# A change to a kernel

A Trainium2 kernel in raw Bass. Each change is traced through the code before it is run; then its result is given, and at the end why.

## The inputs

From the reference program:

~~~python
kernel_name = 'mk_flamingo_gated_d4_seqx_r8_5b54b5'
~~~

The reference program's inputs, by name, type and shape:

~~~text
x: float32 [32, 128, 128]
ctx_2048: float32 [32, 128, 256]
itok_Bx1_68_817: int32 [32, 1]
mask_BxS2_ik0: int32 [32, 128]
mask_BxS2_if0: int32 [32, 128]
g_xattn: float32 [4]
g_ffn: float32 [4]
L0_xattn_b: float32 [128]
L0_ffn_w1_w: float32 [512, 128]
L0_ffn_w1_s: float32 [512]
L0_ffn_w2_w: float32 [512, 128]
L0_ffn_w2_s: float32 [512]
L0_ffn_h1_w: float32 [512, 512]
L0_ffn_h1_s: float32 [512]
L0_ffn_h2_w: float32 [512, 512]
L0_ffn_h2_s: float32 [512]
L0_ffn_w3_w: float32 [128, 512]
L0_ffn_w3_s: float32 [128]
L1_xattn_w_qkv: float32 [384, 128]
L1_xattn_w_proj: float32 [128, 128]
L1_xattn_b_proj: float32 [128]
L1_ffn_g1: float32 [128]
L1_ffn_g2: float32 [128]
L1_ffn_w_down: float32 [128, 64]
L1_ffn_wq: float32 [64, 64]
L1_ffn_wk: float32 [64, 64]
L1_ffn_wv: float32 [64, 64]
L1_ffn_w_up: float32 [64, 128]
L1_ffn_router_w: float32 [128, 8]
L1_ffn_w1: float32 [8, 128, 256]
L1_ffn_w2: float32 [8, 256, 128]
L1_ffn_w3: float32 [8, 128, 256]
L2_xattn_b: float32 [1]
L2_ffn_gamma: float32 [128]
L2_ffn_beta: float32 [128]
L2_ffn_Wg: float32 [8, 128]
L2_ffn_bg: float32 [8]
L2_ffn_W1: float32 [8, 512, 128]
L2_ffn_b1: float32 [8, 512]
L2_ffn_W2: float32 [8, 128, 512]
L2_ffn_b2: float32 [8, 128]
L3_xattn_W_in: float32 [128, 128]
L3_xattn_b_in: float32 [128]
L3_xattn_g_res: float32 [128]
L3_xattn_g_init: float32 [256]
L3_ffn_w_gate: float32 [512, 128]
L3_ffn_w_up: float32 [512, 128]
L3_ffn_w_down: float32 [128, 512]
~~~

## The kernel

This version passes the check below. Parts that the changes do not touch are left out, as marked.

~~~python
from contextlib import ExitStack
import numpy as np
import concourse.bass as bass
from concourse import mybir
F32 = mybir.dt.float32
BF16 = mybir.dt.bfloat16
I32 = mybir.dt.int32
ALU = mybir.AluOpType
ACT = mybir.ActivationFunctionType
AX = mybir.AxisListType
# ... lines 11 to 17 stand in the diff
        ("gamma", 1), ("beta", 1), ("g_res", 1), ("b1", 32))
SMALL = (("w_qkvT", 128, 384), ("w_projT", 128, 128), ("w_down", 128, 64), ("wqk", 64, 128), ("wqk_sw", 64, 128), ("wv", 64, 64),
         ("w_up", 64, 128), ("router_w", 128, 8), ("WgT", 128, 8), ("W_inT", 128, 128))
CST = {}
def by_place(n, d):
    return np.arange(n * d).reshape(n, d).T.reshape(-1)
def const_block():
    f = np.float32
    j = np.arange(128)[:, None]
    t = np.arange(128)[None, :]
    parts = []
    def put(name, a):
        CST[name] = (sum(p.shape[1] for p in parts), a.shape[1])
        parts.append(np.ascontiguousarray(a, f))
# ... lines 32 to 34 left out
    dt = f(-np.log(-np.expm1(logp)))
    a = f(np.exp(-dt))
    put("toep", np.where(t >= j, np.power(np.float64(a), np.maximum(t - j, 0)), 0.0))
    put("iota_t", np.broadcast_to(t, (128, 128)))
# ... lines 39 to 47 left out
    place = np.concatenate([by_place(16, 4), 64 + by_place(16, 4)])
# ... lines 49 to 54 left out
    return np.concatenate(parts, axis=1), float(f(dt * f(np.exp(logp))) / dt)
class Queues:
    def __init__(self, nc, ctx):
# ... lines 58 to 61 left out
        self.sem = {n: ctx.enter_context(nc.semaphore("done_" + n)) for n in self.names}
# ... lines 63 to 65 left out
    def put(self, eng, fn, waits, inc=True):
        self.list[eng].append((fn, tuple(w for w in waits if w is not None), (self.sem[eng], 1) if inc else None))
        if inc:
            self.count[eng] += 1
        return (self.sem[eng], self.count[eng])
    def dma(self, name, out, in_, waits=(), eng="sp", **kw):
        if name not in self.dsem:
            self.dsem[name] = self.ctx.enter_context(self.nc.semaphore("dma_" + name))
            self.dcount[name] = 0
        self.dcount[name] += 16
        self.list[eng].append((lambda e: e.dma_start(out, in_, **kw), tuple(w for w in waits if w is not None),
                               (self.dsem[name], 16)))
        return (self.dsem[name], self.dcount[name])
    def emit(self, eng, handle):
        seen = {}
        for fn, waits, inc in self.list[eng]:
            for s, v in waits:
# ... lines 83 to 88 left out
def build(nc, io, out, cu, stop=99):
    ctx = ExitStack()
    with ctx:
        Q = Queues(nc, ctx)
        def sb(name, shape, dt=F32):
            return ctx.enter_context(nc.sbuf_tensor(name, shape, dt))
        def dve(fn, *w, inc=True):
            return Q.put("dve", fn, w, inc)
        def act(fn, *w):
            return Q.put("act", fn, w)
        def pool(fn, *w):
            return Q.put("pool", fn, (*w, (Q.sem["pool"], Q.count["pool"])))
        def pe(fn, *w, inc=False):
            return Q.put("pe", fn, w, inc)
        PSB = [ctx.enter_context(nc.psum_tensor(f"psb{i}", [128, 512], F32)) for i in (0, 1)]
# ... lines 104 to 106 left out
        PSB = [b[:, :] for b in PSB]
        bank_free = [None] * 8
# ... lines 109 to 113 left out
        X = sb("X", [128, B, D])
        U = sb("U", [128, B, D])
        WB = sb("WB", [128, 6144])
        WS = sb("WS", [128, 1216])
        Q8 = sb("Q8", [128, 3, 4096], BF16)
        K8 = sb("K8", [128, 3, 4096], BF16)
        KS = sb("KS", [128, 3, 4096], BF16)
        HB = sb("HB", [128, 8, 512])
        AT = sb("AT", [128, 2, 512])
        TT = K8[:, :, :].rearrange("p a b -> p (a b)").bitcast(F32)
# ... lines 124 to 131 left out
        trib = sb("trib", [128, 128], BF16)
        bias = sb("bias", [128, 2, 32])
        biasc = sb("biasc", [128, 2, 96], BF16)
# ... lines 135 to 143 stand in the diff
        r32 = sb("r32", [128, 2, 256])
        comp = sb("comp", [128, 4, 3 * 256], BF16)
        vraw = sb("vraw", [128, 3, 256])
        VA = sb("VA", [128, 4, 2 * 144])
        VS = sb("VS", [128, 4, 2 * 144])
        mneg = sb("mneg", [128, 4, 16])
        mres = sb("mres", [128, 16])
        mcb = sb("mcb", [128, 2, 48], BF16)
        mT = sb("mT", [48, 2, 128], BF16)
        rec = sb("rec", [128, 2, 16])
        otmp = sb("otmp", [128, 2, 128])
        oT = sb("oT", [128, 2, 128])
        LG = sb("LG", [128, B, 8])
        GT = sb("GT", [128, B, 8])
        OE = sb("OE", [128, 2, 512])
        def scratch(name, n=128):
            return nc.dram_tensor(name, [NP, 6, n, 256], BF16, kind="Internal").ap()
        sc_k = scratch("sc_k")
        sc_q = [scratch(f"sc_q{i}") for i in range(4)]
        sc_s = scratch("sc_s")
        sc_f = [scratch(f"sc_f{i}", 64) for i in range(2)]
        sp_free = [None, None]
        k_in = {}
        k_raw = {}
        def k_load(p):
            k_raw[p] = Q.dma(f"kin{p % 2}", sp32[:, p % 2, :], io["kT"][:, 256 * p:256 * p + 256], (sp_free[p % 2],))
        cut = (0, 4, 16, 32)
        t_x = []
        def x_load(i):
            t = Q.dma(f"x{i}", X[:, cut[i]:cut[i + 1], :], io["x"][cut[i]:cut[i + 1]].rearrange("b t d -> t b d"))
# ... lines 174 to 189 left out
        def col(name, i=0):
            return cols[:, col_at[name] + i:col_at[name] + i + 1]
# ... lines 192 to 220 left out
        def clear(put, tile, ones):
            t = []
            for p in range(3):
                t1 = put(lambda e, p=p: e.memset(tile[0:96, p, :], 0.0))
                if ones:
                    t1 = put(lambda e, p=p: e.memset(tile[96:128, p, :], 1.0))
                t.append(t1)
            return t
        t_z = [clear(dve, Q8, False), clear(dve, K8, True)]
        t_ones = pool(lambda e: e.memset(VA[:, :, :], 1.0))
        t_ones = pool(lambda e: e.memset(VS[:, :, :], 1.0))
        t_z.append([None] * 3)
        t = dve(lambda e: e.tensor_copy(btmp[:, :], ints[:, 0, :]), t_i)
        t = dve(lambda e: e.tensor_scalar(btmp[:, :], btmp[:, :], C("iota_p"), -1.0, ALU.is_gt, ALU.add), t, t_cst)
        t = dve(lambda e: e.tensor_scalar(bias[:, 0, :], btmp[:, :], 1e12, col("L0_xattn_b"), ALU.mult, ALU.add), t, t_cols)
        t = dve(lambda e: e.tensor_copy(btmp[:, :], ints[:, 1, :]), t)
        t = dve(lambda e: e.tensor_scalar(btmp[:, :], btmp[:, :], -1.0, 1e30, ALU.add, ALU.mult), t)
        t_bias = dve(lambda e: e.tensor_scalar(bias[:, 1, :], btmp[:, :], col("L2_b"), None, ALU.add), t, t_cols)
        t = t_bias
        for i in range(2):
            b3 = biasc[:, i, :].rearrange("p (c b) -> p c b", c=3)
            t = dve(lambda e, i=i, b3=b3: e.tensor_copy(b3[:, 0, :], bias[:, i, :]), t)
            t = dve(lambda e, i=i, b3=b3: e.tensor_tensor(btmp[:, :], bias[:, i, :], b3[:, 0, :], ALU.subtract), t)
            t = dve(lambda e, i=i, b3=b3: e.tensor_copy(b3[:, 1, :], btmp[:, :]), t)
            t = dve(lambda e, i=i, b3=b3: e.tensor_tensor(b3[:, 2, :], btmp[:, :], b3[:, 1, :], ALU.subtract), t)
            tp = pe(lambda e, i=i: e.transpose(PSB[7].bitcast(BF16)[0:96, 128 * i:128 * i + 128], biasc[:, i, :], identb[:, :]),
                    t, t_idb, bank_free[7], inc=True)
# ... lines 248 to 257 stand in the diff
            for j in range(n):
                t = dve(lambda e, j=j: e.bn_aggr(mv[:, k, j, :], st[:, k, j, :]), t)
            m, v = mv[:, k, 0:n, 0:1], mv[:, k, 0:n, 1:2]
            r0, r1 = rs[:, k, 0:n, 0:1], rs[:, k, 0:n, 1:2]
            if rms:
                t = pool(lambda e: e.tensor_tensor(r0, m, m, ALU.mult), t)
                t = pool(lambda e: e.tensor_tensor(r0, r0, v, ALU.add), t)
                t = pool(lambda e: e.tensor_scalar(r0, r0, eps, None, ALU.add), t)
# ... lines 266 to 279 stand in the diff
            dst = xT[:, k, 0:128 * n] if dst is None else dst
            for j in range(n):
                tp = pe(lambda e, j=j: e.transpose(PSB[bank][:, 128 * j:128 * j + 128], xn[:, k, 128 * j:128 * j + 128],
                                                   C("ident")), t, bank_free[bank], t_cst, inc=(j == n - 1))
            xn_free[k] = tp
            s = 1.0 if scale is None else scale
            bz = 0.0 if bcol is None else bcol
            f = ACT.Identity if bcol is not None else ACT.Copy
            ta = act(lambda e: e.activation(dst, PSB[bank][:, 0:128 * n], f, bias=bz, scale=s), tp, xT_free[k], dst_free, t_cols)
            bank_free[bank] = ta
            return ta
        r32_free = [None, None]
        def split(src, dst, t, free, which):
            eng = (pool, dve)[which]
            r = r32[:, which, :]
            t = eng(lambda e: e.tensor_copy(dst[:, 0, :], src), t, free)
            t = eng(lambda e: e.tensor_tensor(r, src, dst[:, 0, :], ALU.subtract), t, r32_free[which])
            t_src = t
            t = eng(lambda e: e.tensor_copy(dst[:, 1, :], r), t)
            t = eng(lambda e: e.tensor_tensor(dst[:, 2, :], r, dst[:, 1, :], ALU.subtract), t)
# ... lines 300 to 303 left out
        def split_out(src, t, dests, p, which=0):
            k = comp_turn[0] % 4
            comp_turn[0] += 1
            dst = comp[:, k, :].rearrange("p (c t) -> p c t", c=3)
            t_src, t = split(src, dst, t, comp_free[k], which)
            tds = []
            for kind, lo, n, sc in dests:
                for c, (at_, m) in enumerate(((0, 3), (3, 2), (5, 1))):
                    if kind == "q":
                        a = dst[lo:lo + n, 0:m, :]
                    else:
                        a = dst[lo:lo + n, c:c + 1, :].broadcast_to([n, m, 256])
# ... lines 316 to 328 stand in the diff
                k_load(p + 2)
        x_tok = dict(enumerate(t_x))
        u_tok = {}
        q8_free = t_z[0]
        k8_free = t_z[1]
        ks_free = t_z[2]
        va_free = [t_ones] * 4
        vs_free = [t_ones] * 4
        vr_free = [None] * 3
        pt_free = [None] * 8
        mn_free = [None] * 4
        mcb_free = [None] * 2
        mres_free = [None]
        mT_free = [None] * 2
        rec_free = [None] * 2
        oe_free = [None] * 2
        side = []
        slot_no = [0]
        misc_turn = [0]
        def soon(fn, delay=2):
            side.append((slot_no[0] + delay, fn))
        def run_side(n):
            for _ in range(n):
                for i, (at_, fn) in enumerate(side):
                    if at_ <= slot_no[0]:
                        side.pop(i)
                        fn()
                        break
        def misc():
# ... lines 358 to 363 stand in the diff
            RQ = 96
            per_s = 4 // nkb
            n_s = H // per_s
            n_st = (H // 4) * nkb
            prepped = {}
# ... lines 369 to 372 left out
            for bk in (4, 5):
                bank_free[bk] = dve(lambda e, bk=bk: e.memset(PSB[bk], 0.0), bank_free[bk])
# ... lines 375 to 381 stand in the diff
                w = [bank_free[bank], *prepped[p]["qk"]]
                extra = bias_i is not None or causal
                for hh in range(per_s):
                    h = i * per_s + hh
                    for kb in range(nkb):
                        o = PSB[bank][:, 128 * (hh * nkb + kb):128 * (hh * nkb + kb) + 128]
                        last = hh == per_s - 1 and kb == nkb - 1
                        t = pe(lambda e, o=o, h=h, kb=kb, st_=(hh == 0 and kb == 0), sp_=not extra: e.matmul(
                            o, head(Q8, p, b2, h, RQ), head(tiles[kb], p, b2, h, RQ), start=st_, stop=sp_,
                            skip_group_check=True), *w, inc=last and not extra)
# ... lines 392 to 400 left out
                tr = dve(lambda e: e.tensor_reduce(mneg[:, b % 4, i * per_s:(i + 1) * per_s],
                                                   PSB[bank].rearrange("p (h k) -> p h k", h=per_s), AX.X, ALU.max, negate=True),
                         t, mn_free[b % 4])
                bank_free[bank] = tr
                if i == n_s - 1:
                    k = b % 2
                    c3 = mcb[:, k, 0:3 * H].rearrange("p (c h) -> p c h", c=3)
                    mn = mneg[:, b % 4, 0:H]
                    t1 = pool(lambda e: e.tensor_copy(c3[:, 0, :], mn), tr, mcb_free[k])
                    t1 = pool(lambda e: e.tensor_tensor(mres[:, 0:H], mn, c3[:, 0, :], ALU.subtract), t1, mres_free[0])
                    mn_free[b % 4] = t1
                    t1 = pool(lambda e: e.tensor_copy(c3[:, 1, :], mres[:, 0:H]), t1)
                    t1 = pool(lambda e: e.tensor_tensor(c3[:, 2, :], mres[:, 0:H], c3[:, 1, :], ALU.subtract), t1)
                    mres_free[0] = t1
                    chain[b] = t1
                    soon(lambda: m_turn(b), 3)
            def m_turn(b):
                p, b2 = divmod(b, 2)
                k = b % 2
                mb = misc()
                o = PSB[mb].bitcast(BF16)[0:3 * H, 0:128]
                t = pe(lambda e: e.transpose(o, mcb[:, k, 0:3 * H], identb[:, :]), chain[b], t_idb, bank_free[mb], inc=True)
# ... lines 423 to 431 stand in the diff
                p, b2 = divmod(b, 2)
                G, kb = divmod(i, nkb)
# ... lines 434 to 437 left out
                for hh in range(4):
                    h = 4 * G + hh
                    o = PSB[bk][:, 128 * hh:128 * hh + 128]
                    t = pe(lambda e, o=o, h=h, hh=hh: e.matmul(o, head(tiles[kb], p, b2, h, 99), head(Q8, p, b2, h, 99),
# ... lines 442 to 448 left out
                bz = 0.0 if bias_i is None else bias[:, bias_i, b:b + 1]
                slot = n % 8
# ... lines 451 to 461 stand in the diff
                b, G, kb, slot, te = u
                got.setdefault((b, G), []).append((kb, slot, te))
                if kb != nkb - 1:
                    return
                p, b2 = divmod(b, 2)
                k = b % 2
                bk = 4 + k
                blocks = got.pop((b, G))
                w = [x[2] for x in blocks] + [*prepped[p]["v"]]
                if G == 0:
                    w.append(bank_free[bk])
                for kb_, slot_, _ in blocks:
                    for hh in range(4):
                        h = 4 * G + hh
                        o = PSB[bk][32 * hh:32 * hh + vd + 1, 128 * G:128 * G + 128]
                        t = pe(lambda e, o=o, h=h, hh=hh, kb_=kb_, slot_=slot_: e.matmul(
                            o, vh(vts[kb_], p, b2)[:, h, :], HB[:, slot_, 128 * hh:128 * hh + 128],
# ... lines 479 to 481 left out
                if G == H // 4 - 1:
                    if b2 == 1:
                        pv_done.add(p)
                        if ctx_kb:
                            va_free[p % 4] = t
                        if self_kb:
                            vs_free[p % 4] = t
                    te = act(lambda e: e.activation(OE[:, k, 0:32 * H], PSB[bk][:, 0:32 * H], ACT.Copy), t, oe_free[k])
                    bank_free[bk] = te
                    soon(lambda: pv_turn(b, te), 2)
            def pv_turn(b, te):
                k = b % 2
                mb = misc()
                for G in range(H // 4):
                    t = pe(lambda e, G=G: e.transpose(PSB[mb][:, 128 * G:128 * G + 128], OE[:, k, 128 * G:128 * G + 128], C("ident")),
                           te, bank_free[mb], inc=(G == H // 4 - 1))
                oe_free[k] = t
                o3 = PSB[mb][:, 0:32 * H].rearrange("p (h d) -> p h d", h=H)
                t = dve(lambda e: e.reciprocal(rec[:, k, 0:H], o3[:, :, vd]), t, rec_free[k])
                t = dve(lambda e: e.tensor_tensor(otmp[:, k, 0:H * vd].rearrange("p (h d) -> p h d", h=H), o3[:, :, 0:vd],
                                                  rec[:, k, 0:H].unsqueeze(2).broadcast_to([128, H, vd]), ALU.mult), t)
                bank_free[mb] = t
# ... lines 504 to 520 stand in the diff
                    tasks.append([lambda i=i: s_unit(tstep, i) for i in range(n_s)])
# ... lines 522 to 533 stand in the diff
                        pv_wait.append(r[1])
                        if len(pv_wait) > PVLAG:
# ... lines 536 to 557 stand in the diff
            return a.rearrange("p (h d) -> p h d", h=16)
        def heads_in(a):
# ... lines 560 to 582 stand in the diff
                t = dve(lambda e: e.scalar_tensor_tensor(out=X[:, b, :], in0=otmp[:, k, :], scalar=tg[:, gi:gi + 1], in1=X[:, b, :],
                                                         op0=ALU.mult, op1=ALU.add), t, t_tg, x_tok[b])
                x_tok[b] = t
# ... lines 586 to 591 left out
        def group_T(g, src, waits, rms=False, scale=None, bcol=None, dst=None, dst_free=None):
            k = g % 2
            t = norm(src, 4, (*waits, xn_free[k]), lambda j: xn[:, k, 128 * j:128 * j + 128], rms=rms)
            return turned(k, 4, bank(), t, scale=scale, bcol=bcol, dst=dst, dst_free=dst_free)
        def xg(g):
            return [x_tok[4 * g + j] for j in range(4)]
        soon(load_weights, 12)
        attention(16, 8, 8, [0], [], prep_ctx(sc_q[0], 8, True), finish_add(0), bias_i=0)
        def y_turn(src, t, free, g):
            bt = bank()
            for j in range(4):
                t = pe(lambda e, j=j: e.transpose(PSB[bt][:, 128 * j:128 * j + 128], src[:, 128 * j:128 * j + 128], C("ident")), t,
# ... lines 604 to 606 left out
        def ffn0():
# ... lines 608 to 619 left out
            def up(g):
# ... lines 621 to 623 left out
                for m in range(4):
                    ba, bb = bank(), bank()
                    ta = pe(lambda e, m=m, ba=ba: e.matmul(PSB[ba], wb["w1T"][:, 128 * m:128 * m + 128], xT[:, k, :], start=True, stop=True),
                            xt[g], bank_free[ba], *t_wb, inc=True)
                    tb = pe(lambda e, m=m, bb=bb: e.matmul(PSB[bb], wb["w2T"][:, 128 * m:128 * m + 128], xT[:, k, :], start=True, stop=True),
# ... lines 629 to 637 left out
            def mix(g, back):
                k = g % 2
                src, dst = space[k][back], space[k][1 - back]
# ... lines 641 to 695 left out
            ks_free[:] = clear(lambda fn: dve(fn, t), KS, True)
# ... lines 697 to 699 left out
        def v_out(bank, p, H, dh, t):
            dst = VS[:, p % 4, 0:2 * H * (dh + 1)].rearrange("p (n d) -> p n d", d=dh + 1)
            t = act(lambda e: e.activation(dst[:, :, 0:dh], PSB[bank][:, 0:2 * H * dh].rearrange("p (n d) -> p n d", d=dh), ACT.Copy),
                    t, vs_free[p % 4])
# ... lines 704 to 727 stand in the diff
                    t = pe(lambda e, j=j: e.matmul(PSB[mb][:, 128 * j:128 * j + 128], xT[:, k, 128 * j:128 * j + 128],
                                                   wsm["w_qkvT"][:, 256:384], start=True, stop=True), got["T"], bank_free[mb], inc=(j == 1))
# ... lines 730 to 740 stand in the diff
                    mb = misc()
                    tp = pe(lambda e: e.transpose(PSB[mb][0:n, 0:128], otmp[:, k, 0:n], C("ident")), t, bank_free[mb], inc=True)
                    rec_free[k] = tp
                    ta = act(lambda e: e.activation(oT[0:n, k, :], PSB[mb][0:n, 0:128], ACT.Copy), tp, oT_free[k])
                    bank_free[mb] = ta
                    def mul():
                        mb = misc()
                        tm = pe(lambda e: e.matmul(PSB[mb][:, 0:128], oT[0:n, k, :], wsm[wname], start=True, stop=True), ta, t_ws,
# ... lines 749 to 751 left out
                    soon(mul)
                soon(turn)
            return finish
        ptmp_free = [None] * 2
        def end_x1(b, k, t, mb):
            t = dve(lambda e: e.tensor_tensor(AT[:, 0, 128 * k:128 * k + 128], PSB[mb][:, 0:128], rows[:, 1, :], ALU.add), t, t_row1,
                    ptmp_free[k])
            bank_free[mb] = t
            t = dve(lambda e: e.scalar_tensor_tensor(out=X[:, b, :], in0=AT[:, 0, 128 * k:128 * k + 128], scalar=tg[:, 1:2], in1=X[:, b, :],
                                                     op0=ALU.mult, op1=ALU.add), t, x_tok[b], t_tg)
            x_tok[b] = ptmp_free[k] = t
        if stop >= 3:
            attention(16, 8, 8, [0], [0], prep_x1, finish_mm(128, "w_projT", end_x1))
        t_m = None
        def load_moe1(t):
# ... lines 767 to 782 stand in the diff
                       bank_free[mb], inc=True)
                xT_free[k] = t
                got["c"] = bank_free[mb] = act(lambda e: e.activation(sp32[0:64, k, :], PSB[mb][0:64, 0:256], ACT.Copy), t, sp_free[k])
            def qk():
                mb = misc()
                c = sp32[0:64, k, :]
                pe(lambda e: e.matmul(PSB[mb][:, 0:256], wsm["wqk"], c, start=True, stop=True), got["c"], bank_free[mb])
                t = pe(lambda e: e.matmul(PSB[mb][:, 256:512], wsm["wqk_sw"], c, start=True, stop=True), inc=True)
                P = PSB[mb].rearrange("p (a b t) -> p a b t", a=2, b=2)
                o = [AT[:, 0, 256 * i:256 * i + 256] for i in range(2)]
                o3 = [x.rearrange("p (b t) -> p b t", b=2) for x in o]
                t1 = dve(lambda e: e.tensor_tensor(o3[0], P[:, 0], C("cos").unsqueeze(1).broadcast_to([128, 2, 128]), ALU.mult), t, ptmp_free[0])
# ... lines 795 to 801 stand in the diff
                    t = pe(lambda e, j=j: e.matmul(PSB[mb][:, 64 * j:64 * j + 64], sp32[0:64, k, 128 * j:128 * j + 128], wsm["wv"],
                                                   start=True, stop=True), bank_free[mb], inc=(j == 1))
# ... lines 804 to 813 stand in the diff
        def set_ones(d):
            for q in range(4):
                for vt, fr in ((VA, va_free), (VS, vs_free)):
                    fr[q] = pool(lambda e, vt=vt, q=q: e.memset(vt[:, q, :], 1.0), fr[q])
        def moe_front(g, rms, wname, scale, bcol, eps_row=None, first=None):
            dst = TT[:, 512 * g:512 * g + 512]
            t = group_T(g, U[:, 4 * g:4 * g + 4, :], [u_tok[4 * g + j] for j in range(4)], rms=rms, scale=scale, bcol=bcol,
                        dst=dst, dst_free=first)
# ... lines 822 to 825 left out
            P = PSB[ba][:, 0:32].rearrange("p (b e) -> p b e", b=4)
# ... lines 827 to 878 left out
        def moe_back(g, ex, hid, w2, t_hid, hid_free, y_tok):
# ... lines 880 to 892 left out
            ta = act(lambda e: e.activation(OE[:, i, :], PSB[bg], ACT.Copy), tg_, tmp_free[i])
# ... lines 894 to 938 left out
        if stop >= 4:
# ... lines 940 to 948 left out
            def up1(g, ex):
                hid, th = [], []
                for c in range(2):
# ... lines 952 to 954 left out
                    ta = pe(lambda e, o=o, ba=ba: e.matmul(PSB[ba], WB[:, o:o + 128], TT[:, 512 * g:512 * g + 512], start=True, stop=True),
                            t_m, tt, bank_free[ba], inc=True)
                    tb = pe(lambda e, o=o, bb=bb: e.matmul(PSB[bb], WB[:, 2048 + o:2048 + o + 128], TT[:, 512 * g:512 * g + 512],
                                                           start=True, stop=True), bank_free[bb], inc=True)
                    t = act(lambda e, ba=ba, c=c: e.activation(AT[:, c, :], PSB[ba], ACT.Silu), ta, at_free[c])
                    bank_free[ba] = t
                    t = dve(lambda e, bb=bb, c=c, slot=slot: e.tensor_tensor(HB[:, slot, :], PSB[bb], AT[:, c, :], ALU.mult), t, tb,
                            chunk_free[slot])
                    bank_free[bb] = at_free[c] = t
                    hid.append(HB[:, slot, :])
                    th.append(t)
# ... lines 966 to 969 left out
            moe(5, up1, 2, lambda x, c: WB[:, 4096 + 256 * x + 128 * c:4096 + 256 * x + 128 * c + 128], None, t_gate)
        if stop >= 5:
# ... lines 972 to 978 stand in the diff
        rows2 = sb("rows2", [128, 8])
        b2 = sb("b2", [8, 128])
        if stop >= 6:
            t_rows2 = Q.dma("rows2", rows2[:, :], io["bg"].rearrange("(a n) -> a n", a=1).broadcast_to([128, 8]))
            t_b2 = Q.dma("b2", b2[:, :], io["b2"])
            W1 = Q8[:, :, :].rearrange("p a b -> p (a b)").bitcast(F32)
            W2 = KS[:, :, :].rearrange("p a b -> p (a b)").bitcast(F32)
            t_w1 = Q.dma("w1", W1[:, 0:4096], io["W1T"], tuple(q8_free))
            k8w = list(k8_free)
            for g in range(NG):
                t = norm(X[:, 4 * g:4 * g + 4, :], 4, xg(g), lambda j, g=g: U[:, 4 * g + j, :])
                for j in range(4):
                    u_tok[4 * g + j] = t
                tt, tl = moe_front(g, False, "WgT", col("gamma"), col("beta"), eps_row=rows2[:, :], first=t if g else k8w[0])
            t_gate = gate_split(gates(tl, 1e-8, pt_free), comp_free)
            chunk_free = [t_gate] * 8
            gT = sp32[0:8, :, :].rearrange("p a b -> p (a b)")
# ... lines 996 to 1008 left out
            def up2(g, ex):
                hid, th = [], []
                for c in range(4):
# ... lines 1012 to 1014 left out
                    ta = pe(lambda e, o=o, ba=ba: e.matmul(PSB[ba], W1[:, o:o + 128], TT[:, 512 * g:512 * g + 512], start=True, stop=True),
# ... lines 1016 to 1027 left out
        if stop >= 7:
            t_pe = (Q.sem["pe"], Q.count["pe"])
# ... lines 1030 to 1095 left out
        if stop >= 8:
            t_pe = (Q.sem["pe"], Q.count["pe"])
# ... lines 1098 to 1115 left out
            qT = comp[:, 2:4, 0:512]
            q2 = Q8[:, 0, 0:2048].rearrange("p (k w) -> p k w", k=4)
            q2T = Q8[:, 1, 0:2048].rearrange("p (k w) -> p k w", k=4)
            sc = sb("sc", [128, 2, 4, 8])
# ... lines 1120 to 1149 left out
            def ffn3_up(b, t_q, t_sc):
# ... lines 1151 to 1153 left out
                ta = pe(lambda e: e.matmul(PSB[ba], qT[:, k, 128 * j:128 * j + 128], wt[:, 0, :], start=True, stop=True), t_q, t_wt,
                        bank_free[ba], inc=True)
                tb = pe(lambda e: e.matmul(PSB[bb], qT[:, k, 128 * j:128 * j + 128], wt[:, 1, :], start=True, stop=True), bank_free[bb],
# ... lines 1157 to 1169 left out
            def ffn3_down(b, t, ti):
# ... lines 1171 to 1179 left out
                for c in range(4):
                    t2 = pe(lambda e, c=c: e.matmul(PSB[b1_][:, 0:128], q2T[:, s4, 128 * c:128 * c + 128], wt[:, 2, 128 * c:128 * c + 128],
# ... lines 1182 to 1249 left out
def kernel(**inputs):
# ... lines 1251 to 1255 left out
    io = {k[3:]: nc.dram_tensor(k, v.shape, mybir.dt.from_np(v.dtype), kind="ExternalInput").ap() for k, v in arrays.items()}
# ... lines 1257 to 1260 left out
~~~

## The check

Each version is built for the chip and then run in the instruction-level simulator with its race detector on. The run must end, and the outputs must be finite and agree with the reference within bounds. A version can fail by a data race, a semaphore race, a deadlock, NaN or inf, wrong values, a read of memory that it has not written, or a refusal by the build. The simulator fills memory that was never written with NaN and refuses most reads of bytes that still belong to an earlier tile. The race detector takes semaphore waits and drains, with what follows from them, as order. Queue order serves between TensorE's matmuls and transposes, except in the row-tile case below; on another engine it does not order a compute instruction's write after an earlier compute instruction's read, whatever the distance. It also counts as data races, when nothing orders them, two engines on one PSUM bank and 32-partition quadrant, reads included; two matmuls from different row tiles of one tiling mode into one bank and quadrant; and two Pool instructions in which different Q7 cores both read or both write the same 16 partitions, the cores being counted from each operand's start partition. A wait on an engine's compute instruction covers its earlier compute instructions. Most reads of SBUF or PSUM bytes last written under another tensor's name are refused, padding included.

## Change 1, to the kernel above

~~~diff
--- before.py
+++ after.py
@@ -11,7 +11,6 @@
 B, S, D = 32, 128, 128
 NP = B // 2
 NG = B // 4
-LAG = 2
 PVLAG = 2
 EPS = 1e-5
 COLS = (("L0_xattn_b", 1), ("L2_b", 1), ("w1_s", 4), ("w2_s", 4), ("h1_s", 4), ("h2_s", 4), ("w3_s", 1), ("g1", 1), ("g2", 1),
@@ -135,9 +134,9 @@
         biasT = sb("biasT", [96, 2, 128], BF16)
         btmp = sb("btmp", [128, 32])
         ints = sb("ints", [128, 3, 32], I32)
-        st = sb("st", [128, 2, 4, 6])
-        mv = sb("mv", [128, 2, 4, 2])
-        rs = sb("rs", [128, 2, 4, 2])
+        st = sb("st", [128, 4, 4, 6])
+        mv = sb("mv", [128, 4, 4, 2])
+        rs = sb("rs", [128, 4, 4, 2])
         xn = sb("xn", [128, 2, 512])
         xT = sb("xT", [128, 2, 512])
         sp32 = sb("sp32", [128, 2, 256])
@@ -248,10 +247,10 @@
             t = dve(lambda e, i=i: e.tensor_copy(biasT[:, i, :], PSB[7].bitcast(BF16)[0:96, 128 * i:128 * i + 128]), tp)
             bank_free[7] = t
         t_biasT = t
-        st_free = [None, None]
+        st_free = [None] * 4
         turn = [0]
-        def norm(src, n, waits, outs, eps=EPS, rms=False, width=128, view=lambda a: a):
-            k = turn[0] % 2
+        def norm_in(src, n, waits, eps=EPS, rms=False):
+            k = turn[0] % 4
             turn[0] += 1
             for j in range(n):
                 t = dve(lambda e, j=j: e.bn_stats(st[:, k, j, :], src[:, j, :]), *waits, st_free[k])
@@ -266,14 +265,19 @@
             else:
                 t = pool(lambda e: e.tensor_scalar(r0, v, eps, None, ALU.add), t)
             t = pool(lambda e: e.tensor_tensor(r1, r0, C("half")[:, 0:n].unsqueeze(2), ALU.pow), t, t_cst)
+            return src, n, k, t, rms
+        def norm_out(state, outs, waits=(), width=128, view=lambda a: a):
+            src, n, k, t, rms = state
             for j in range(n):
                 if rms:
-                    t2 = dve(lambda e, j=j: e.tensor_scalar(outs(j), view(src[:, j, 0:width]), rs[:, k, j, 1:2], None, ALU.mult), t)
+                    t2 = dve(lambda e, j=j: e.tensor_scalar(outs(j), view(src[:, j, 0:width]), rs[:, k, j, 1:2], None, ALU.mult), t, *waits)
                 else:
                     t2 = dve(lambda e, j=j: e.tensor_scalar(outs(j), view(src[:, j, :]), mv[:, k, j, 0:1], rs[:, k, j, 1:2],
-                                                            ALU.subtract, ALU.mult), t)
+                                                            ALU.subtract, ALU.mult), t, *waits)
             st_free[k] = t2
             return t2
+        def norm(src, n, waits, outs, rms=False):
+            return norm_out(norm_in(src, n, waits, rms=rms), outs)
         xn_free = [None, None]
         xT_free = [None, None]
         def turned(k, n, bank, t, scale=None, bcol=None, dst=None, dst_free=None):
@@ -316,13 +320,17 @@
                     td = Q.dma(f"comp{k}", sc[p, at_:at_ + m].rearrange("c p t -> p c t"), a, (t,))
             comp_free[k] = td
             return t_src, td
-        def load_rows(tile, name, sc, p, dh, H, waits):
+        def load_rows(tile, name, sc, at_, dh, H, p, waits):
+            dst = place(tile, at_, H)
             if dh == 16:
                 for par in range(2):
                     src = sc[p].rearrange("c (d h e) t -> (c d) h e t", d=8, e=2)[:, :, par, :]
-                    t = Q.dma(f"{name}{p % 3}", tile[48 * par:48 * par + 48, p % 3, 0:2048].rearrange("r (h t) -> r h t", h=8), src, waits)
+                    t = Q.dma(f"{name}{at_}", dst[48 * par:48 * par + 48, :].rearrange("r (h t) -> r h t", h=8), src, waits)
                 return t
-            return Q.dma(f"{name}{p % 3}", tile[0:6 * dh, p % 3, 0:H * 256], sc[p].rearrange("c (d h) t -> (c d) (h t)", d=dh), waits)
+            return Q.dma(f"{name}{at_}", dst[0:6 * dh, :], sc[p].rearrange("c (d h) t -> (c d) (h t)", d=dh), waits)
+        def place(tile, at_, H):
+            w = 256 * H
+            return tile[:, at_ * w // 4096, at_ * w % 4096:at_ * w % 4096 + w]
         def k_split(p):
             sp_free[p % 2], k_in[p] = split_out(sp32[:, p % 2, :], k_raw[p], (("k", 0, 128, sc_k),), p, 1)
             if p + 2 < NP:
@@ -358,6 +366,8 @@
             misc_turn[0] += 1
             return 6 + misc_turn[0] % 2
         def attention(H, dh, vd, ctx_kb, self_kb, prep, finish, bias_i=None, causal=False):
+            R = 48 // H
+            LAG = 2 if H == 16 else 4
             nkb = len(ctx_kb) + len(self_kb)
             tiles = [K8] * len(ctx_kb) + [KS] * len(self_kb)
             vts = [VA] * len(ctx_kb) + [VS] * len(self_kb)
@@ -375,7 +385,7 @@
             def vh(vt, p, b2):
                 return vt[:, p % 4, 0:2 * H * (vd + 1)].rearrange("p (b h d) -> p b h d", b=2, h=H)[:, b2]
             def head(tile, p, b2, h, rows_):
-                return tile[0:rows_, p % 3, 256 * h + 128 * b2:256 * h + 128 * b2 + 128]
+                return place(tile, p % R, H)[0:rows_, 256 * h + 128 * b2:256 * h + 128 * b2 + 128]
             def s_unit(b, i):
                 p, b2 = divmod(b, 2)
                 bank = i % 2
@@ -423,9 +433,9 @@
                 mcb_free[k] = t
                 t = act(lambda e: e.activation(mT[0:3 * H, k, :], o, ACT.Copy), t, mT_free[k])
                 bank_free[mb] = t
-                dst = Q8[96:99, p % 3, 0:H * 256].rearrange("c (h t) -> c h t", h=H)[:, :, 128 * b2:128 * b2 + 128]
+                dst = place(Q8, p % R, H)[96:99, :].rearrange("c (h t) -> c h t", h=H)[:, :, 128 * b2:128 * b2 + 128]
                 for c in range(3):
-                    t2 = Q.dma(f"m{k}", dst[c:c + 1], mT[c * H:c * H + H, k, :], (t, *prepped[p]["qk"]))
+                    t2 = Q.dma(f"m{k}", dst[c:c + 1], mT[c * H:c * H + H, k, :], (t, *prepped[p]["qk"]), eng="act")
                 mT_free[k] = t2
                 ready_m[b] = t2
             def st_unit(b, i):
@@ -451,11 +461,11 @@
                 te = act(lambda e: e.activation(HB[:, slot, :], PSB[bk], ACT.Exp, bias=bz), t, pt_free[slot], t_bias)
                 bank_free[bk] = te
                 if b2 == 1 and i == n_st - 1:
-                    q8_free[p % 3] = t
+                    q8_free[p % R] = t
                     if ctx_kb:
-                        k8_free[p % 3] = t
+                        k8_free[p % R] = t
                     if self_kb:
-                        ks_free[p % 3] = t
+                        ks_free[p % R] = t
                 return (b, G, kb, slot, te)
             got = {}
             def pv_unit(u):
@@ -504,17 +514,35 @@
                 finish(b, k, t)
             coming = {}
             pv_done = set()
+            at_ = lambda p: p % R
             def stage(p):
                 if len(coming.get(p, ())) > 1:
                     if coming[p][0].__name__ == "vv" and p >= 4 and p - 4 not in pv_done:
                         soon(lambda: stage(p), 1)
                     else:
                         coming[p].pop(0)()
-            for p in (0, 1):
-                *first, last = prep(p)
-                for f in first:
+            def copy(p):
+                if p >= 4 and p - 4 not in pv_done:
+                    soon(lambda: copy(p), 1)
+                else:
+                    prepped[p]["v"].append(prepped[p].pop("copy")())
+            def loaded(p):
+                for f in coming[p][:-1]:
                     f()
-                prepped[p] = last()
+                prepped[p] = coming.pop(p)[-1]()
+                if "copy" in prepped[p]:
+                    soon(lambda: copy(p), 4)
+            load_step = {p: max(2 * (p - R) + 1 + LAG, 2 * p - 4) for p in range(NP)}
+            ahead = [p for p in range(NP) if load_step[p] < 0]
+            both = [prep(p, at_) for p in ahead]
+            n = len(both[0]) - 1
+            for i in range(n + 2 * len(both) - 2):
+                for j, fs in enumerate(both):
+                    if 0 <= i - 2 * j < n:
+                        fs[i - 2 * j]()
+            for p, fs in zip(ahead, both):
+                coming[p] = fs[-1:]
+                loaded(p)
             for tstep in range(B + LAG):
                 tasks = []
                 if tstep < B:
@@ -522,12 +550,12 @@
                 if tstep >= LAG:
                     tasks.append([lambda i=i: ("st", st_unit(tstep - LAG, i)) for i in range(n_st)])
                 order = sorted(((i + 0.5) / len(g), gi, f) for gi, g in enumerate(tasks) for i, f in enumerate(g))
-                pp = (tstep + 5) // 2
-                if (tstep == 0 or tstep % 2 == 1) and pp < NP:
-                    coming[pp] = prep(pp)
-                    gap = max(2, (n_s + n_st) // 4)
-                    for i in range(len(coming[pp]) - 1):
-                        soon(lambda pp=pp: stage(pp), 1 + i * gap)
+                for pp in range(NP):
+                    if pp not in ahead and max(0, load_step[pp] - (2 if H == 16 else 4)) == tstep:
+                        coming[pp] = prep(pp, at_)
+                        gap = max(2, (n_s + n_st) // 5)
+                        for i in range(len(coming[pp]) - 1):
+                            soon(lambda pp=pp: stage(pp), 1 + i * gap)
                 for _, _, f in order:
                     r = f()
                     if r is not None:
@@ -536,22 +564,22 @@
                             pv_unit(pv_wait.pop(0))
                     slot_no[0] += 1
                     run_side(2 if len(side) > 5 else 1)
-                if tstep % 2 == 1 and (tstep + 3) // 2 in coming:
-                    pp = (tstep + 3) // 2
-                    for f in coming[pp][:-1]:
-                        f()
-                    prepped[pp] = coming.pop(pp)[-1]()
+                for pp in range(NP):
+                    if load_step[pp] == tstep:
+                        loaded(pp)
             while pv_wait:
                 pv_unit(pv_wait.pop(0))
             while side:
                 slot_no[0] += 8
                 run_side(1)
-        def load_v(p, H, dh):
+        def load_v(p):
             k = p % 3
-            tv = Q.dma(f"vr{k}", vraw[:, k, :].rearrange("p (b d) -> p b d", b=2),
-                       io["ctx_2048"][2 * p:2 * p + 2, :, 128:256].rearrange("b t d -> t b d"), (vr_free[k],))
+            return Q.dma(f"vr{k}", vraw[:, k, :].rearrange("p (b d) -> p b d", b=2),
+                         io["ctx_2048"][2 * p:2 * p + 2, :, 128:256].rearrange("b t d -> t b d"), (vr_free[k],))
+        def copy_v(p, H, dh, tv):
+            k = p % 3
             dst = VA[:, p % 4, 0:2 * H * (dh + 1)].rearrange("p (n d) -> p n d", d=dh + 1)
-            t = pool(lambda e: e.tensor_copy(dst[:, :, 0:dh], vraw[:, k, :].rearrange("p (n d) -> p n d", d=dh)), tv, va_free[p % 4])
+            t = dve(lambda e: e.tensor_copy(dst[:, :, 0:dh], vraw[:, k, :].rearrange("p (n d) -> p n d", d=dh)), tv, va_free[p % 4])
             vr_free[k] = t
             return t
         def heads_out(a):
@@ -560,23 +588,23 @@
             return a.rearrange("p (d h) -> p h d", h=16)
         def prep_ctx(sc, dh, first):
             H = 128 // dh
-            def prep(p):
+            def prep(p, at_):
                 k = p % 2
                 got = {}
-                def query():
-                    t = norm(X[:, 2 * p:2 * p + 2, :], 2, (x_tok[2 * p], x_tok[2 * p + 1], xn_free[k]),
-                             lambda j: heads_in(xn[:, k, 128 * j:128 * j + 128]), view=heads_out)
-                    got["n"] = t
-                def query_T():
-                    t = turned(k, 2, misc(), got["n"], scale=float(np.float32(dh ** -0.5)))
-                    xT_free[k], got["q"] = split_out(xT[:, k, 0:256], t, (("q", 0, 128, sc),), p)
-                    if first:
-                        k_split(p)
+                def n1():
+                    got["s"] = norm_in(X[:, 2 * p:2 * p + 2, :], 2, (x_tok[2 * p], x_tok[2 * p + 1]))
+                def n2():
+                    got["n"] = norm_out(got["s"], lambda j: heads_in(xn[:, k, 128 * j:128 * j + 128]), (xn_free[k],), view=heads_out)
+                def qT():
+                    got["T"] = turned(k, 2, misc(), got["n"], scale=float(np.float32(dh ** -0.5)))
+                def parts():
+                    xT_free[k], got["q"] = split_out(xT[:, k, 0:256], got["T"], (("q", 0, 128, sc),), p)
                 def loads():
-                    tq = load_rows(Q8, "q8", sc, p, dh, H, (got["q"], q8_free[p % 3]))
-                    tk = load_rows(K8, "k8", sc_k, p, dh, H, (k_in[p], k8_free[p % 3]))
-                    return {"qk": [tq, tk], "v": [load_v(p, H, dh)]}
-                return [query, query_T, loads]
+                    tk = load_rows(K8, "k8", sc_k, at_(p), dh, H, p, (k_in[p], k8_free[at_(p)]))
+                    tq = load_rows(Q8, "q8", sc, at_(p), dh, H, p, (got["q"], q8_free[at_(p)]))
+                    tv = load_v(p)
+                    return {"qk": [tq, tk], "v": [], "copy": lambda: copy_v(p, H, dh, tv)}
+                return [n1, n2, *([lambda: k_split(p)] if first else []), qT, parts, loads]
             return prep
         def finish_add(gi):
             def finish(b, k, t):
@@ -704,24 +732,26 @@
             bank_free[bank] = t
             return t
         oT_free = [None] * 2
-        def prep_x1(p):
+        def prep_x1(p, at_):
             k = p % 2
             got = {}
             def n1():
-                got["n"] = norm(X[:, 2 * p:2 * p + 2, :], 2, (x_tok[2 * p], x_tok[2 * p + 1], xn_free[k]),
-                                lambda j: xn[:, k, 128 * j:128 * j + 128])
+                got["s"] = norm_in(X[:, 2 * p:2 * p + 2, :], 2, (x_tok[2 * p], x_tok[2 * p + 1]))
             def n2():
+                got["n"] = norm_out(got["s"], lambda j: xn[:, k, 128 * j:128 * j + 128], (xn_free[k],))
+            def n3():
                 got["T"] = turned(k, 2, misc(), got["n"])
             def qk():
                 mb = misc()
                 w = wsm["w_qkvT"]
                 pe(lambda e: e.matmul(PSB[mb][:, 0:256], w[:, 0:128], xT[:, k, 0:256], start=True, stop=True), got["T"], t_ws, bank_free[mb])
                 t = pe(lambda e: e.matmul(PSB[mb][:, 256:512], w[:, 128:256], xT[:, k, 0:256], start=True, stop=True), inc=True)
-                ta = act(lambda e: e.activation(sp32[:, 0, :], PSB[mb][:, 0:256], ACT.Copy, scale=float(np.float32(8 ** -0.5))), t, sp_free[0])
-                tb = act(lambda e: e.activation(sp32[:, 1, :], PSB[mb][:, 256:512], ACT.Copy), t, sp_free[1])
-                bank_free[mb] = tb
-                sp_free[0], got["q"] = split_out(sp32[:, 0, :], ta, (("q", 0, 128, sc_q[1]),), p)
-                sp_free[1], got["k"] = split_out(sp32[:, 1, :], tb, (("k", 0, 128, sc_s),), p, 1)
+                got["ta"] = act(lambda e: e.activation(sp32[:, 0, :], PSB[mb][:, 0:256], ACT.Copy, scale=float(np.float32(8 ** -0.5))), t, sp_free[0])
+                got["tb"] = act(lambda e: e.activation(sp32[:, 1, :], PSB[mb][:, 256:512], ACT.Copy), t, sp_free[1])
+                bank_free[mb] = got["tb"]
+            def parts():
+                sp_free[0], got["q"] = split_out(sp32[:, 0, :], got["ta"], (("q", 0, 128, sc_q[1]),), p)
+                sp_free[1], got["k"] = split_out(sp32[:, 1, :], got["tb"], (("k", 0, 128, sc_s),), p, 1)
             def vv():
                 mb = misc()
                 for j in range(2):
@@ -730,11 +760,12 @@
                 xT_free[k] = t
                 got["v"] = v_out(mb, p, 16, 8, t)
             def loads():
-                tq = load_rows(Q8, "q8", sc_q[1], p, 8, 16, (got["q"], q8_free[p % 3]))
-                tk = load_rows(K8, "k8", sc_k, p, 8, 16, (k_in[p], k8_free[p % 3]))
-                t2 = load_rows(KS, "ks", sc_s, p, 8, 16, (got["k"], ks_free[p % 3]))
-                return {"qk": [tq, tk, t2], "v": [load_v(p, 16, 8), got["v"]]}
-            return [n1, n2, qk, vv, loads]
+                tk = load_rows(K8, "k8", sc_k, at_(p), 8, 16, p, (k_in[p], k8_free[at_(p)]))
+                tq = load_rows(Q8, "q8", sc_q[1], at_(p), 8, 16, p, (got["q"], q8_free[at_(p)]))
+                t2 = load_rows(KS, "ks", sc_s, at_(p), 8, 16, p, (got["k"], ks_free[at_(p)]))
+                tv = load_v(p)
+                return {"qk": [tq, tk, t2], "v": [got["v"]], "copy": lambda: copy_v(p, 16, 8, tv)}
+            return [n1, n2, n3, qk, parts, vv, loads]
         def finish_mm(n, wname, end):
             def finish(b, k, t):
                 def turn():
@@ -767,16 +798,21 @@
             for name, at in (("m1", 0), ("m3", 2048), ("m2", 4096)):
                 tt = Q.dma("wb2", WB[:, at:at + 2048], io[name], (t,))
             return tt
-        def prep_f1(p):
+        def prep_f1(p, at_):
             k = p % 2
             got = {}
             if p < 3:
                 ks_free[p % 3] = pool(lambda e: e.memset(KS[0:64, p % 3, :], 0.0), ks_free[p % 3])
             def n1():
-                t = norm(X[:, 2 * p:2 * p + 2, :], 2, (x_tok[2 * p], x_tok[2 * p + 1]), lambda j: U[:, 2 * p + j, :])
+                got["s"] = norm_in(X[:, 2 * p:2 * p + 2, :], 2, (x_tok[2 * p], x_tok[2 * p + 1]))
+            def n2():
+                t = norm_out(got["s"], lambda j: U[:, 2 * p + j, :])
                 u_tok[2 * p] = u_tok[2 * p + 1] = t
-                t = norm(U[:, 2 * p:2 * p + 2, :], 2, (t, xn_free[k]), lambda j: xn[:, k, 128 * j:128 * j + 128], rms=True)
-                got["T"] = turned(k, 2, misc(), t, scale=col("g1"))
+                got["s"] = norm_in(U[:, 2 * p:2 * p + 2, :], 2, (t,), rms=True)
+            def n3():
+                got["n"] = norm_out(got["s"], lambda j: xn[:, k, 128 * j:128 * j + 128], (xn_free[k],))
+            def n4():
+                got["T"] = turned(k, 2, misc(), got["n"], scale=col("g1"))
             def cc():
                 mb = misc()
                 t = pe(lambda e: e.matmul(PSB[mb][0:64, 0:256], wsm["w_down"], xT[:, k, 0:256], start=True, stop=True), got["T"], t_ws,
@@ -795,7 +831,9 @@
                 t1 = dve(lambda e: e.tensor_tensor(o3[1], P[:, 1], C("sin").unsqueeze(1).broadcast_to([128, 2, 128]), ALU.mult), t)
                 bank_free[mb] = t1
                 t1 = dve(lambda e: e.tensor_tensor(o[0], o[0], o[1], ALU.add), t1)
-                ptmp_free[0], got["q"] = split_out(o[0], t1, (("q", 0, 64, sc_f[0]), ("k", 64, 64, sc_f[1])), p)
+                got["r"] = t1
+            def parts():
+                ptmp_free[0], got["q"] = split_out(AT[:, 0, 0:256], got["r"], (("q", 0, 64, sc_f[0]), ("k", 64, 64, sc_f[1])), p)
             def vv():
                 mb = misc()
                 for j in range(2):
@@ -804,10 +842,10 @@
                 sp_free[k] = t
                 got["v"] = v_out(mb, p, 16, 4, t)
             def loads():
-                tq = load_rows(Q8, "q8", sc_f[0], p, 4, 16, (got["q"], q8_free[p % 3]))
-                tk = load_rows(KS, "ks", sc_f[1], p, 4, 16, (got["q"], ks_free[p % 3]))
+                tq = load_rows(Q8, "q8", sc_f[0], at_(p), 4, 16, p, (got["q"], q8_free[at_(p)]))
+                tk = load_rows(KS, "ks", sc_f[1], at_(p), 4, 16, p, (got["q"], ks_free[at_(p)]))
                 return {"qk": [tq, tk], "v": [got["v"]]}
-            return [n1, cc, qk, vv, loads]
+            return [n1, n2, n3, n4, cc, qk, parts, vv, loads]
         def end_f1(b, k, t, mb):
             t = dve(lambda e: e.tensor_tensor(U[:, b, :], PSB[mb][:, 0:128], U[:, b, :], ALU.add), t, u_tok[b])
             bank_free[mb] = u_tok[b] = t
@@ -972,7 +1010,8 @@
             t_pe = (Q.sem["pe"], Q.count["pe"])
             t_ks = [Q.dma("w2", KS[:, :, :].rearrange("p a b -> p (a b)").bitcast(F32)[:, 0:4096], io["W2T"], tuple(ks_free))]
             t = pool(lambda e: e.memset(K8[96:128, :, :], 1.0), t_pe)
-            k8_free = [t] * 3
+            k8_free[:] = [t] * 6
+            q8_free[:] = [t_pe] * 6
             pt_free[:] = [t_pe] * 8
             set_ones(16)
             attention(8, 16, 16, [0], [], prep_ctx(sc_q[3], 16, False), finish_add(2), bias_i=1)
~~~

### Trace

1. Hunks in order.
 - `LAG` leaves module scope.
 - `st`, `mv`, `rs` grow from 2 to 4 slots.
 - `norm` is split into `norm_in`/`norm_out`, with `st_free` of 4.
 - `load_rows` and `place` address Q8/K8/KS by ring index, with DMA names `q80`..`q85`.
 - `attention` gets `R = 48 // H` and `LAG = 2 if H == 16 else 4`; `head` uses `place`.
 - The `m{k}` DMAs move to the ACT queue.
 - The free lists are indexed `p % R`.
 - A new prologue, `load_step`, `loaded` and `copy` appear; the schedule of `prep` changes.
 - `load_v` is split, and the VA copy goes from Pool to DVE.
 - `prep_ctx`, `prep_x1`, `prep_f1` are cut into more stages.
 - `k8_free` and `q8_free` become 6 long before the H=8 attention.

2. Does `place` stay in bounds? For H=16, w=4096 and R=3, so at_=0,1,2 gives plane 0,1,2, columns 0:4096. For H=8, w=2048 and R=6, so at_=5 gives plane 10240//4096=2, columns 2048:4096. For dh=16 each parity covers 48 rows and 8×256=2048 columns, which matches. The lists hold 6 entries before R=6 is used. This closes.

3. Is a ring slot reloaded before its last reader is queued? H=16: `load_step` = 2p-3. The last ST unit of pair p-3 is batch 2p-5, at tstep 2p-5+2 = 2p-3, and `loaded` runs at the end of that tstep. H=8: `load_step` = max(2p-7, 2p-4) = 2p-4, later than the 2p-7 of pair p-6. `q8_free[p % R] = t` is therefore current.

4. The `m{k}` DMAs on ACT wait on `t`, the activation that wrote mT, and on `prepped[p]["qk"]`. ACT issues HWDGE legally. The next activation into `mT[:, k]` waits `mT_free[k] = t2`, the full count, so increments of two batches cannot mix. Every wait names something queued earlier in program order, so in-order queues cannot form a cycle there.

5. `copy(p)` must be queued before PV of pair p, because `"v"` starts without the copy's token. In the first attention copies 0 and 1 are due 4 slots after the start; PV of batch 0 comes after tstep 2, slot 8 or more. In H=8, copies 0 and 1 run at slot 4 (step 8 below) and ST only starts at tstep 4. The DVE copy waits `tv` and `va_free`, and `vr_free` returns to the next load. Closed.

6. Do stages of different pairs overwrite shared staging? In x1, `qk` writes both halves of sp32 and `parts` sets `sp_free`. In the prologue, at i=4 pair 0 does `parts`, and at i=5 pair 1 does `qk`. In the loop (8 slots in tstep 0) pair 2 has `parts` due at slot 13 and pair 3 has `qk` due at 18. In f1, `parts` of pair 0 is at i=6 and `qk` of pair 1 at i=7. Closed. The 4 slots of `st` suffice, since at most three `norm_in` results stand open in the starts traced.

7. Next is `mcb`, indexed `k = b % 2`. `s_unit` at its last unit queues Pool writes of `c3` in `mcb[:, k]`, waiting `mcb_free[k]`. That token is only renewed when `m_turn` queues the transpose: `mcb_free[k] = t`. So `m_turn(b)` must be queued before the last S unit of batch b+2. It is queued through `soon(lambda: m_turn(b), 3)`, and `run_side` takes the first due entry in list order, two per slot if more than 5 stand in `side`. Does the new stage traffic delay it?

8. H=8 start: per_s=4, n_s=2, n_st=2, LAG=4, so tsteps 0 to 3 have only 2 slots each. `ahead` = [0,1], which leaves copy0 and copy1 due at slot 4 (the start counted as 0; the preceding attention drained `side`). `max(0, load_step[pp] - 4) == 0` holds for pp=2 (0), 3 (2) and 4 (4). All three preps begin at tstep 0, with gap 2 and four stages each, due at 1,3,5,7: 2a–2d, 3a–3d, 4a–4d.
 - Slot 1, after S(0,0): 2a and 3a run.
 - S(0,1) writes `mcb[:, 0]` and appends m0, due at slot 4, behind all twelve stages. Slot 2: 4a runs. The end of tstep 0 calls `loaded(2)`, which appends copy2; the left-over entries 2b, 2c, 2d stay in the list as empty calls.
 - Slot 3, after S(1,0): 2b (empty) and 3b.
 - Slot 4, after S(1,1): copy0 and copy1. m0 is due but behind them. List now: 2c, 2d, 3c, 3d, 4b, 4c, 4d, m0, copy2, m1.
 - tstep 2 adds 5a–5d. Slot 5, after S(2,0): 2c (empty) and 3c.
 - S(2,1) now queues Pool writes into `mcb[:, 0]`, and m0 has not been queued.
 - Slot 6: 4b and 4c. Slot 7: 2d and 3d (both empty or due, in list order). Slot 8: 4d, then m0.

9. Correction for slot 7: `loaded(3)` at the end of tstep 2 emptied pair 3, so 3d is an empty call as well; the position of m0 does not change. By the same count S(3,1) in tstep 3 precedes m1.

10. Could another wait order the two accesses? The Pool writes for batch 2 wait `tr` of batch 2, Pool's own previous instruction, and `mcb_free[0]`, which still holds a token from before batch 0's use. The m0 transpose waits `chain[0]`, `t_idb` and `bank_free[mb]`. `chain[0]` is the Pool tick of batch 0, before batch 2. The misc banks last served 3c and 4c, whose ACT copies wait transposes of xn built on Pool norm work queued before S(2,1). S units of batch 3 on TensorE wait `tr` tokens of DVE reductions, not Pool's batch 2 writes; those reductions wait `mn_free[2]`, which still holds a token from before batch 2's writes. So nothing makes the PE read follow or precede the Pool write. The Trainium skill's big picture page states that engines run in parallel and synchronise only through semaphores; program text does not order Pool against TensorE. Lines 392 to 400 of `s_unit` are left out, but the printed token is renewed only in `m_turn`.

11. Does an earlier attention fail likewise? First one: n_s=4, tstep 0 and 1 have 4 slots, only pair 2 starts at tstep 0. m0 is due near slot 6 behind five stages and two copies, with two entries per slot, and S(2,3) falls beyond slot 12. m0 comes in time. x1 has more slots per tstep and is safer. The fault therefore appears first in the last attention, `attention(8, 16, 16, ...)`.

12. Weighing: ring addressing, the ACT DMAs, the DVE copy and the staging buffers close. The `mcb` overwrite follows from a fixed build-time queue order, so the unordered pair exists on every run. The values might even survive, since mcb only carries a softmax shift, but the detector counts the access pair. Forecast: a data race between Pool's write of `mcb[:, 0]` for batch 2 and TensorE's transpose of it for batch 0, in the H=8 attention.

Verdict before the run: it fails with a data race (chance of passing: 7 in 100).

### Result

The version failed with a data race.

~~~text
RaceCondition: Single-core race (core 0)
READ(mcb) without proper synchronization with prior op WRITE(mcb) which is Pool instruction #898, but this READ is only synchronized with Pool instructions through #889.
Prior Instruction I-28092 :  PL TensorCopy wait:S[done_pool]>=892 out=[dt.bfloat16@mcb_set:[[96, 128], [1, 8]]] in=[dt.float32@mneg_set+32:[[64, 128], [1, 8]]]  update:S[done_pool]++1
Current Instruction I-11456 :  PE Matmult wait:S[done_act]>=1222 out=[dt.bfloat16@psb6_set:[[1024, 24], [1, 128]]] in=[dt.bfloat16@identb_set:[[128, 128], [1, 128]], dt.bfloat16@mcb_set:[[96, 128], [1, 24]]] start_tensor_calc=True stop_tensor_calc=True is_transpose=True tile_size=(128, 32) tile_position=(0, 0)  update:S[done_pe]++1
~~~

## Trying a fix

Step 8 found it: Pool #898 is batch 2's TensorCopy from `mneg_set+32` (slot 2, eight heads) into `mcb[:, 0]`; the PE transpose of 24 columns is batch 0's late `m_turn`, covered only through #889. `m_turn` must be queued before `mcb_free[k]` is reused.

~~~diff
--- before.py
+++ after.py
@@ -424,5 +424,5 @@
                     mres_free[0] = t1
                     chain[b] = t1
-                    soon(lambda: m_turn(b), 3)
+                    side.insert(0, (slot_no[0] + 3, lambda: m_turn(b)))
             def m_turn(b):
                 p, b2 = divmod(b, 2)
~~~

With H=8, the last S unit of batch b+2 comes at least four slots after that of batch b. `m_turn(b)` is due after three and now leads the list, so its transpose renews `mcb_free[k]` first. Stages keep their relative order. Copies and `pv_turn` may slip a slot; counted by hand they still precede their users, `pv_turn` with little margin. A second fault that the first hid in the last attention or later phases is the main risk. Chance of passing: 80 in 100.

The patched version passed the check.

The run confirms that building `m_turn` ahead of older entries removes the race, and that no further fault was reported in the last attention or in later phases; the patched version was not run on a chip. The patch cures the fault, and no wait or buffer is added. It gives up first-due-in-list order for `m_turn`, so copies, stages and `pv_turn` can slip. Within `attention`, `oe_free[k]` is likewise renewed only in `pv_turn`, which keeps its place at the tail.

## Why change 1 failed

The rule is the check's, and the Trainium skill agrees that engines synchronise only through semaphores. In the kernel before the change only pair 2's second stage stood ahead of `m0` in `side`, so `m0` ran at slot 4, before S(2,1). A chip could transpose batch 2's maxima for batch 0. The shift cancels in the softmax unless it overflows or underflows, so harm to the outputs is unclear (not run).

The trace in hindsight. Step 8 decided it, with step 7's observation that `mcb_free[k]` is renewed only in `m_turn`; step 10 showed that nothing else orders the pair. The slot count holds on recount.

One detail in step 8 is false: "behind all twelve stages". 2a and 3a had already run, so ten stages and two copies stood ahead of `m0`. Step 11 makes the same slip for the first attention with "behind five stages and two copies": pair 2's first two stages had run by slot 3, so three stages, two copies and `load_weights`, not due before slot 12, stood ahead; its conclusion that `m0` comes in time holds. Step 5 says that PV of batch 0 "comes after tstep 2" in the first attention; its first unit is queued within tstep 2, once three ST units stand in `pv_wait`, and copies 0 and 1 still precede it.

Step 10 leaned on the left-out lines of `s_unit`; the message settles that doubt, since it reports the read as not synchronised with batch 2's write. Step 9's second fault, S(3,1) before `m1`, is removed in the patched version by the same line: `m1` is built at slot 6, before S(3,1).

To carry over. When a change puts more work into a build-time queue of deferred calls, count by hand whether each deferred reader is still built before the next writer of its buffer slot, because a free token renewed inside the deferred call is stale until then.
